# A change to a kernel

A Trainium2 kernel in Tile for eight cores. Each change is traced through the code before it is run; then its result is given, and at the end why.

## The inputs

From the reference program:

~~~python
kernel_name = 'mk_xattn_ffn_d2_seqx_r8_c8e7ea'
~~~

The reference program's inputs, by name, type and shape, before any split over the cores:

~~~text
x: bfloat16 [8, 128, 256]
ctx_2048: bfloat16 [8, 128, 256]
L0_xattn_ssm_kernel: bfloat16 [16, 256]
L0_xattn_D: bfloat16 [16]
L0_ffn_Wr: bfloat16 [256, 8]
L0_ffn_Wg: bfloat16 [8, 256, 256]
L0_ffn_Wu: bfloat16 [8, 256, 256]
L0_ffn_Wd: bfloat16 [8, 256, 256]
L1_xattn_theta_w: bfloat16 [64, 128]
L1_xattn_theta_b: bfloat16 [64]
L1_xattn_phi_w: bfloat16 [64, 128]
L1_xattn_phi_b: bfloat16 [64]
L1_xattn_g_w: bfloat16 [64, 128]
L1_xattn_g_b: bfloat16 [64]
L1_xattn_ln_gamma: bfloat16 [64, 256]
L1_xattn_ln_beta: bfloat16 [64, 256]
L1_xattn_out_w: bfloat16 [128, 64]
L1_xattn_out_b: bfloat16 [128]
L1_ffn_gate_w: bfloat16 [32, 256]
L1_ffn_w11: bfloat16 [32, 128, 256]
L1_ffn_w33: bfloat16 [32, 128, 256]
L1_ffn_w22: bfloat16 [32, 256, 128]
L1_ffn_sw1: bfloat16 [256, 256]
L1_ffn_sw2: bfloat16 [256, 256]
L1_ffn_sw3: bfloat16 [256, 256]
~~~

## The kernel

This version passes the check below.

~~~python
from concourse import mybir
import concourse.bass as bass
from concourse.kernels.custom_comms import mesh
A = mybir.ActivationFunctionType
O = mybir.AluOpType
X = mybir.AxisListType.X
BF = mybir.dt.bfloat16
HF = mybir.dt.float16
F32 = mybir.dt.float32
G = [list(range(8))]
S8 = ("core_a", "core_b", "hbm")
def input_shard_spec():
    r = {n: (S8, None, None) for n in ("x", "ctx_2048", "L1_ffn_w11", "L1_ffn_w33", "L1_ffn_w22")}
    for n in ("L1_ffn_sw1", "L1_ffn_sw3", "L1_ffn_sw2"):
        r[n] = (S8, None)
    return r
def kernel(tc, ins, outs):
    nc = tc.nc
    E = mybir.EngineType
    with tc.tile_pool(name="sb", bufs=1) as sb, tc.tile_pool(name="wk", bufs=2) as wk, tc.tile_pool(
        name="ps", bufs=2, space=bass.MemoryType.PSUM
    ) as ps, tc.tile_pool(name="acc", bufs=1, space=bass.MemoryType.PSUM) as accp, tc.tile_pool(
        name="dr", bufs=1, space=bass.MemoryType.DRAM
    ) as dr:
        wallA = sb.tile([128, 8, 4, 4, 128], BF, name="wallA")
        wallB = sb.tile([128, 8, 4, 256], BF, name="wallB")
        wallS = sb.tile([128, 8, 192], BF, name="wallS")
        every = sb.tile([128, 8, 256], BF, name="every")
        with tc.collective(
            replica_groups=G, shared_outs=[wallA[:], wallB[:], wallS[:], every[:]], sems=11
        ) as co, tc.manual_schedule(engines={E.PE, E.Activation, E.Pool, E.DVE, E.SP}):
            body(tc, ins, outs, sb, wk, ps, accp, dr, wallA, wallB, wallS, every, co)
W1 = 2
W3 = (2, 0, 0, 0, 0, 0, 2, 4)
def body(tc, ins, outs, sb, wk, ps, accp, dr, wallA, wallB, wallS, every, co):
    nc = tc.nc
    V, S, P, T = nc.vector, nc.scalar, nc.gpsimd, nc.tensor
    ld = nc.sync.dma_start
    cnt = [0]
    def mtile(shape, dt, tag="m"):
        cnt[0] += 1
        return ps.tile(shape, dt, name=f"pm{cnt[0]}", tag=tag)
    def sbt(name, shape, dt):
        return sb.tile(shape, dt, name=name)
    ssm = ins["L0_xattn_ssm_kernel"]
    pad = dr.tile([2, 256], BF, name="pad")
    s_ap, p_ap = ssm[:, :], pad[:, :]
    ctx = sbt("ctx", [128, 256], BF)
    ld(ctx[:], ins["ctx_2048"][0])
    x0 = sbt("x0", [128, 256], BF)
    ld(x0[:], ins["x"][0])
    TT = sbt("TT", [128, 16, 256], BF)
    def loadTT(lo, hi):
        ld(TT[:, lo:hi, :], bass.AP(s_ap.tensor, s_ap.offset + lo * 256 - 127, [[1, 128], [256, hi - lo], [1, 256]]))
    loadTT(8, 12)
    ld(pad[:, :], ssm[0:1, :].to_broadcast([2, 256]))
    loadTT(12, 16)
    loadTT(1, 4)
    loadTT(4, 8)
    ld(TT[:, 0, :], bass.AP(p_ap.tensor, p_ap.offset + 129, [[1, 128], [1, 256]]))
    raw = {}
    for n in ("w11", "w33", "w22"):
        raw[n] = sbt("raw" + n, [128, 4 * 256], BF)
    def ownload(n):
        ld(raw[n][:].rearrange("p (e d) -> p e d", e=4), ins["L1_ffn_" + n].rearrange("e i d -> i e d"))
    ownload("w11")
    ownload("w33")
    wr = sbt("wr", [128, 2, 8], BF)
    ld(wr[:], ins["L0_ffn_Wr"].rearrange("(c p) e -> p c e", p=128))
    Wg, Wu, Wd = (sbt(n, [128, 8, 2, 256], BF) for n in ("Wg", "Wu", "Wd"))
    shst = sbt("shst", [128, 256], BF)
    thg = sbt("thg", [128, 128], BF)
    small = [(shst[k * 32 : k * 32 + 32, :], ins["L1_ffn_" + n][:, :]) for k, n in enumerate(("sw1", "sw3", "sw2", "gate_w"))]
    small += [(thg[k * 64 : k * 64 + 64, :], ins["L1_xattn_" + n][:, :]) for k, n in enumerate(("theta_w", "g_w"))]
    gamma, beta = sbt("gamma", [128, 128], BF), sbt("beta", [128, 128], BF)
    for t, n in ((gamma, "L1_xattn_ln_gamma"), (beta, "L1_xattn_ln_beta")):
        for c in range(2):
            small.append((t[c * 64 : c * 64 + 64, :], ins[n][:, c * 128 : c * 128 + 128]))
    phn = sbt("phn", [64, 128], BF)
    outw = sbt("outw", [128, 2, 64], BF)
    ow_ap = ins["L1_xattn_out_w"][:, :]
    more = [
        (phn[:], ins["L1_xattn_phi_w"][:, :]),
        (outw[:], bass.AP(ow_ap.tensor, ow_ap.offset, [[64, 128], [0, 2], [1, 64]])),
    ]
    sm = {}
    for n in ("theta_b", "phi_b"):
        sm[n] = sbt(n, [128, 1], BF)
        V.memset(sm[n][:], 0.0)
        more.append((sm[n][64:128, :], ins["L1_xattn_" + n][:].unsqueeze(1)))
    outbr, gbr = sbt("outbr", [128, 128], BF), sbt("gbr", [128, 64], BF)
    V.memset(outbr[:], 0.0)
    V.memset(gbr[:], 0.0)
    more.append((outbr[0:1, :], ins["L1_xattn_out_b"][:].unsqueeze(0)))
    more.append((gbr[0:1, :], ins["L1_xattn_g_b"][:].unsqueeze(0)))
    small[6:6] = more
    def some(n):
        for _ in range(n):
            ld(*small.pop(0))
    for lo, hi in ((0, 4), (4, 6), (6, 8)):
        for t, n in ((Wg, "L0_ffn_Wg"), (Wu, "L0_ffn_Wu")):
            ld(t[:, lo:hi], ins[n][lo:hi].rearrange("e (c p) i -> p e c i", p=128))
            some((hi - lo) // 2)
    for lo, hi in ((0, 4), (4, 6), (6, 8)):
        ld(Wd[:, lo:hi], ins["L0_ffn_Wd"][lo:hi].rearrange("e (c p) i -> p e c i", p=128))
        some((hi - lo) // 2)
    ld(
        raw["w22"][:].rearrange("p (e c i) -> p e c i", e=4, c=2),
        ins["L1_ffn_w22"].rearrange("e (c p) i -> p e c i", p=128),
    )
    while small:
        ld(*small.pop(0))
    ident = sbt("ident", [128, 128], BF)
    P.memset(ident[:], 1.0)
    P.affine_select(ident[:], ident[:], pattern=[[-1, 128]], compare_op=O.is_equal, fill=0.0, base=0, channel_multiplier=1)
    msk = sbt("msk", [128, 128], BF)
    P.memset(msk[:], 1.0)
    P.affine_select(msk[:], msk[:], pattern=[[1, 128]], compare_op=O.is_ge, fill=0.0, base=-127, channel_multiplier=1)
    Dc = sbt("Dc", [128, 1], BF)
    P.dma_start(Dc[:], ins["L0_xattn_D"][:].unsqueeze(1).to_broadcast([16, 8]))
    bd = sbt("bd", [128, 16, 8], BF)
    P.memset(bd[:], 1.0)
    P.affine_select(bd[:], bd[:], pattern=[[-8, 16], [0, 8]], compare_op=O.is_ge, fill=0.0, base=0, channel_multiplier=1)
    P.affine_select(bd[:], bd[:], pattern=[[8, 16], [0, 8]], compare_op=O.is_ge, fill=0.0, base=7, channel_multiplier=-1)
    mhalf = sbt("mhalf", [128, 1], F32)
    V.memset(mhalf[:], -0.5)
    fz = sbt("fz", [128, 512], BF)
    V.memset(fz[:], 0.5)
    onesr = sbt("onesr", [128, 256], BF)
    V.memset(onesr[:], 1.0)
    smT = sbt("smT", [128, 256], BF)
    V.memset(smT[:, 0:64], 0.0)
    ws = sbt("ws", [128, 128], BF)
    V.memset(ws[:, 32:128], 0.0)
    def warm(t, n):
        for _ in range(n):
            T.matmul(t[:], fz[:, 0:128], fz[:], start=True, stop=True, skip_group_check=True)
    def warm1(t):
        T.matmul(t[:, 0:256], fz[:, 0:128], fz[:, 0:256], start=True, stop=True, skip_group_check=True)
    epsc = sbt("epsc", [128, 2], F32)
    V.memset(epsc[:], 0.0)
    V.memset(epsc[:, 1:2], 128e-5)
    onesF = sbt("onesF", [128, 128], F32)
    V.memset(onesF[:], 1.0 / 16384.0)
    dmy = sbt("dmy", [128, 4], F32)
    S.activation(dmy[:, 0:1], mhalf[:], A.Silu)
    identh = sbt("identh", [128, 128], HF)
    V.tensor_copy(identh[:], ident[:])
    ident256 = sbt("ident256", [128, 128], BF)
    V.tensor_scalar(ident256[:], ident[:], 256.0, None, op0=O.mult)
    identF = sbt("identF", [128, 128], F32)
    V.tensor_copy(identF[:], ident[:])
    ident16 = sbt("ident16", [128, 128], BF)
    V.tensor_scalar(ident16[:], ident[:], 16.0, None, op0=O.mult)
    def lnstats(src, k):
        st = sbt(f"st{k}", [128, 6], F32)
        V.bn_stats(st[:], src)
        mv = sbt(f"mv{k}", [128, 2], F32)
        V.bn_aggr(mv[:], st[:])
        rs = sbt(f"rs{k}", [128, 1], F32)
        V.tensor_scalar(mv[:, 1:2], mv[:, 1:2], 1e-5, None, op0=O.add)
        P.tensor_tensor(rs[:], mv[:, 1:2], mhalf[:], op=O.pow)
        return mv, rs
    def center(src, mv, k):
        xc = sbt(f"xc{k}", [128, 256], HF)
        V.tensor_scalar(xc[:], src, mv[:, 0:1], None, op0=O.subtract)
        return xc
    def normT(xc, rs, k):
        dgr = sbt(f"dgr{k}", [128, 128], HF)
        V.tensor_scalar(dgr[:], identh[:], rs[:], None, op0=O.mult)
        d = [sbt(f"xnT{k}{c}", [128, 128], HF) for c in range(2)]
        for c in range(2):
            pt = mtile([128, 128], F32)
            T.matmul(pt[:], xc[:, c * 128 : (c + 1) * 128], dgr[:], start=True, stop=True)
            (V.tensor_copy if c == 0 else S.copy)(d[c][:], pt[:])
        return d
    def transpose2(src, name, copy):
        pt = mtile([128, 2, 128], HF)
        for c in range(2):
            T.transpose(pt[:, c, :], src[:, c * 128 : (c + 1) * 128], identh[:])
        d = sbt(name, [128, 2, 128], HF)
        copy(d[:], pt[:])
        return d
    wt = accp.tile([128, 512], F32, name="wt", tag="acc2")
    warm(wt, 3)
    crev = sbt("crev", [128, 2, 128], BF)
    V.tensor_copy(crev[:, 0, :], ctx[:, 127::-1])
    V.tensor_copy(crev[:, 1, :], ctx[:, 255:127:-1])
    ctp = mtile([128, 2, 128], F32)
    for c in range(2):
        T.matmul(ctp[:, c, :], crev[:, c, :], ident[:], start=True, stop=True)
    ctxT = sbt("ctxT", [128, 2, 128], HF)
    S.mul(ctxT[:], ctp[:], 0.25)
    q = sbt("q", [128, 256], HF)
    kv = [sbt(f"kv{c}", [128, 16, 8, 8], HF) for c in range(2)]
    def mkkv(e, c, hf):
        cc = ctxT[:, c, hf * 64 : hf * 64 + 64].rearrange("p (h i) -> p h i", i=8)
        e.tensor_tensor(
            kv[c][:, hf * 8 : hf * 8 + 8],
            cI[:, c] if hf else cc.unsqueeze(3).to_broadcast([128, 8, 8, 8]),
            cc.unsqueeze(2).to_broadcast([128, 8, 8, 8]),
            op=O.mult,
        )
    def mask(e, lo, hi):
        e.tensor_tensor(
            TT[:, lo:hi, 0:128], TT[:, lo:hi, 0:128], msk[:].unsqueeze(1).to_broadcast([128, hi - lo, 128]), op=O.mult
        )
    cI = sbt("cI", [128, 2, 8, 8, 8], HF)
    for c in range(2):
        S.copy(
            cI[:, c],
            ctxT[:, c, 64:128].rearrange("p (h i) -> p h i", i=8).unsqueeze(3).to_broadcast([128, 8, 8, 8]),
        )
    st0 = sbt("st0", [128, 6], F32)
    V.bn_stats(st0[:], x0[:])
    mv0 = sbt("mv0", [128, 2], F32)
    V.bn_aggr(mv0[:], st0[:])
    V.tensor_scalar(mv0[:, 1:2], mv0[:, 1:2], 1e-5, 256.0, op0=O.add, op1=O.mult)
    rq = sbt("rq", [128, 1], F32)
    P.tensor_tensor(rq[:], mv0[:, 1:2], mhalf[:], op=O.pow)
    mkkv(P, 0, 0)
    mask(V, 8, 12)
    mkkv(V, 0, 1)
    V.tensor_scalar(q[:], x0[:], mv0[:, 0:1], rq[:], op0=O.subtract, op1=O.mult)
    mkkv(V, 1, 1)
    mask(V, 12, 16)
    mask(V, 1, 4)
    mask(V, 4, 8)
    mkkv(P, 1, 0)
    mask(P, 0, 1)
    bdD = sbt("bdD", [128, 128], BF)
    P.tensor_tensor(bdD[:], bd[:].rearrange("p a b -> p (a b)"), Dc[:].to_broadcast([128, 128]), op=O.mult)
    wq = sbt("wq", [128, 256], HF)
    P.tensor_tensor(wq[:], ctx[:], q[:], op=O.mult)
    warm(wt, 5)
    qT = transpose2(q, "qT", S.copy)
    xr = accp.tile([128, 256], F32, name="xr", tag="acc")
    T.matmul(xr[:], ident[:], x0[:], start=True, stop=False, skip_group_check=True)
    prod = sbt("prod", [128, 2, 16, 8, 8], HF)
    yts = {}
    for hf in (1, 0):
        for lc in range(2):
            yt = mtile([128, 8, 8, 8], F32, tag="g" if lc == 0 else "u")
            for h in (1, 2, 3, 4, 5, 6, 7, 0):
                hh = hf * 8 + h
                o = yt[:, h].rearrange("p i j -> p (i j)")
                r0 = kv[0][:, hh].rearrange("p i j -> p (i j)")
                r1 = kv[1][:, hh].rearrange("p i j -> p (i j)")
                if lc == 0:
                    T.matmul(o, TT[:, hh, 0:128], r0, start=True, stop=True)
                else:
                    T.matmul(o, TT[:, hh, 128:256], r0, start=True, stop=False)
                    T.matmul(o, TT[:, hh, 0:128], r1, start=False, stop=True)
            qv = qT[:, lc, hf * 64 : hf * 64 + 64].rearrange("p (h i) -> p h i", i=8)
            if lc == 1:
                ye = sbt(f"ye{hf}", [128, 8, 8, 8], HF)
                S.copy(ye[:], yt[:])
                yt = ye
            yts[hf, lc] = yt, qv
    dps = mtile([128, 256], F32)
    T.matmul(dps[:], bdD[:], wq[:], start=True, stop=True)
    for hf, lc, lo, hi in ((1, 0, 0, 8), (0, 0, 0, 8), (1, 1, 0, 8), (0, 1, 0, 4), (0, 1, 4, 8)):
        yt, qv = yts[hf, lc]
        V.tensor_tensor(
            prod[:, lc, hf * 8 : hf * 8 + 8, :, lo:hi],
            yt[:, :, :, lo:hi],
            qv[:, :, lo:hi].unsqueeze(2).to_broadcast([128, 8, 8, hi - lo]),
            op=O.mult,
        )
    dt_ = sbt("dt_", [128, 256], HF)
    V.tensor_tensor(dt_[:], dps[:], ctx[:], op=O.mult)
    owz = sbt("owz", [128, 2, 128], BF)
    P.memset(owz[:], 0.0)
    ownA = sbt("ownA", [128, 4, 4, 128], BF)
    ownB = sbt("ownB", [128, 4, 256], BF)
    def owntr(k, tag):
        pt = mtile([128, 4, 128], BF, tag=tag)
        for w in range(2):
            for dc in range(2):
                o = k * 256 + dc * 128
                T.transpose(pt[:, w * 2 + dc, :], raw[("w11", "w33")[w]][:, o : o + 128], ident[:])
        S.copy(ownA[:, k], pt[:])
    owntr(0, "g")
    for lc in range(2):
        for i in range(8):
            T.matmul(
                xr[:, lc * 128 : lc * 128 + 128],
                prod[:, lc].rearrange("p h j i -> p (h j) i")[:, :, i],
                ident256[:],
                start=False,
                stop=(i == 7),
                skip_group_check=True,
            )
    T.matmul(xr[:], ident16[:], dt_[:], start=False, stop=True, skip_group_check=True)
    mv1, rs1 = lnstats(xr[:], 1)
    xc1 = center(xr[:], mv1, 1)
    owntr(1, "u")
    owntr(2, "g")
    owntr(3, "u")
    warm(wt, W1)
    xn1T = normT(xc1, rs1, 1)
    def bcast(dst, src_, k, pat):
        co.remote_dma_broadcast_einops(dst, src_, remote_sem=co.sems[k], repeat=pat)
        co.wait_inc(co.sems[k], 16, acquire=[dst])
    def bcastA(k):
        bcast(wallA[:, :, 2 * k : 2 * k + 2], ownA[:, 2 * k : 2 * k + 2], k, "R p k a f -> S p R k a f")
    lp = mtile([128, 8], F32)
    for c in range(2):
        T.matmul(lp[:], xn1T[c][:], wr[:, c, :], start=(c == 0), stop=(c == 1))
    def up0(e2, mid=None):
        pts = []
        for W, tag in ((Wg, "g"), (Wu, "u")):
            pt = mtile([128, 2, 2, 128], F32, tag=tag)
            pts.append(pt)
            for e in range(2):
                for c in range(2):
                    for hc in range(2):
                        T.matmul(
                            pt[:, c, e, :],
                            W[:, e2 * 2 + e, hc, c * 128 : c * 128 + 128],
                            xn1T[hc][:],
                            start=(hc == 0),
                            stop=(hc == 1),
                        )
            if tag == "g" and mid:
                mid()
        return pts
    lg = lp
    m8 = sbt("m8", [128, 8], F32)
    V.max(m8[:], lg[:])
    nb = sbt("nb", [128, 1], F32)
    V.tensor_scalar(nb[:], m8[:, 0:1], m8[:, 1:2], -0.5, op0=O.add, op1=O.mult)
    th0 = sbt("th0", [128, 8], F32)
    S.activation(th0[:], lg[:], A.Tanh, bias=nb[:])
    sel = sbt("sel", [128, 8], F32)
    V.tensor_scalar(sel[:], lg[:], m8[:, 1:2], 0.5, op0=O.is_ge, op1=O.mult)
    c0 = sbt("c0", [128, 8], HF)
    V.scalar_tensor_tensor(c0[:], th0[:], 1.0, sel[:], op0=O.add, op1=O.mult)
    cb0 = sbt("cb0", [128, 8, 128], BF)
    fl = lambda t: t[:].rearrange("p c e t -> p c (e t)")
    def silu0(gp, up, evac):
        sg = wk.tile([128, 2, 2, 128], BF, name="sg", tag="sg")
        S.activation(sg[:], gp[:], A.Silu)
        if evac:
            us = wk.tile([128, 2, 2, 128], HF, name="us", tag="us")
            S.copy(us[:], up[:])
            up = us
        return sg, up
    def act0c(sg):
        V.tensor_scalar(sg[:], sg[:], 7.0, -7.0, op0=O.min, op1=O.max)
    def act0m(su):
        hu = wk.tile([128, 2, 2, 128], BF, name="hu", tag="hu")
        V.tensor_tensor(hu[:], su[0][:], su[1][:], op=O.mult)
        return hu
    def act0b(hu, e2, eng):
        cbv = cb0[:, e2 * 2 : e2 * 2 + 2, :].rearrange("p e t -> p (e t)").unsqueeze(1).to_broadcast([128, 2, 256])
        hc_ = sbt(f"hc_{e2}", [128, 2, 2, 128], BF)
        eng.tensor_tensor(fl(hc_), fl(hu), cbv, op=O.mult)
        return hc_
    def down0(e2, hc_):
        for e in range(2):
            for c in range(2):
                T.matmul(
                    xr[:],
                    hc_[:, c, e, :],
                    Wd[:, e2 * 2 + e, c, :],
                    start=False,
                    stop=(e2 == 3 and e == 1 and c == 1),
                    skip_group_check=True,
                )
    def cbc0(qd):
        cp = mtile([128, 4, 128], F32)
        for e in range(4):
            T.matmul(cp[:, e, :], c0[:, qd * 4 + e : qd * 4 + e + 1].to_broadcast([128, 128]), ident[:], start=True, stop=True)
        cps.append(cp)
    cps = []
    def cbe(qd, cp):
        cp(cb0[:, qd * 4 : qd * 4 + 4, :], cps[qd][:])
    p0 = up0(0)
    sg0 = silu0(*p0, True)
    p1 = up0(1, mid=lambda: cbc0(0))
    cbc0(1)
    act0c(sg0[0])
    m0 = act0m(sg0)
    sg1 = wk.tile([128, 2, 2, 128], BF, name="sg", tag="sg")
    S.activation(sg1[:], p1[0][:], A.Silu)
    us1 = wk.tile([128, 2, 2, 128], HF, name="us", tag="us")
    S.copy(us1[:], p1[1][:])
    cbe(0, S.copy)
    sg1 = (sg1, us1)
    act0c(sg1[0])
    cbe(1, V.tensor_copy)
    m1 = act0m(sg1)
    h0 = act0b(m0, 0, V)
    h1 = act0b(m1, 1, P)
    p2 = up0(2)
    sg2 = silu0(*p2, True)
    act0c(sg2[0])
    m2 = act0m(sg2)
    p3 = up0(3)
    sg3 = silu0(*p3, True)
    act0c(sg3[0])
    h2 = act0b(m2, 2, V)
    S.activation(dmy[:, 1:2], mhalf[:], A.Exp)
    m3 = wk.tile([128, 2, 2, 128], BF, name="hu", tag="hu")
    h3 = sbt("hc_3", [128, 2, 2, 128], BF)
    for e in range(2):
        V.tensor_tensor(m3[:, :, e, :], sg3[0][:, :, e, :], sg3[1][:, :, e, :], op=O.mult)
    for e in range(2):
        V.tensor_tensor(
            h3[:, :, e, :], m3[:, :, e, :], cb0[:, 6 + e, :].unsqueeze(1).to_broadcast([128, 2, 128]), op=O.mult
        )
    down0(0, h0)
    down0(1, h1)
    down0(2, h2)
    down0(3, h3)
    hold = sbt("hold", [128, 3], BF)
    P.tensor_copy(hold[:, 2:3], h3[:, 0, 0, 0:1])
    bcastA(0)
    mv2, rs2 = lnstats(xr[:], 2)
    xc2 = center(xr[:], mv2, 2)
    shp = mtile([128, 2, 128], BF)
    for dc in range(2):
        T.transpose(shp[:, dc, :], shst[:, dc * 128 : dc * 128 + 128], ident[:])
    smp = mtile([128, 320], BF)
    T.transpose(smp[:, 0:128], thg[:], ident[:])
    T.transpose(smp[:, 128:192], phn[:], ident[:64, :64])
    T.transpose(smp[:, 192:320], outw[:].rearrange("p c l -> p (c l)"), ident[:])
    ownS = sbt("ownS", [128, 192], BF)
    gaT = sbt("gaT", [128, 2, 32], BF)
    S.copy(smT[:, 64:256], smp[:, 0:192])
    S.copy(
        ownS[:].rearrange("p (f a w) -> p a w f", a=2, w=3), shp[:, :, 0:96].rearrange("p a (w f) -> p a w f", f=32)
    )
    S.copy(gaT[:], shp[:, :, 96:128])
    for c in range(2):
        S.copy(owz[c * 64 : c * 64 + 64, c, :], smp[c * 64 : c * 64 + 64, 192:320])
    bcast(wallS[:], ownS[:], 3, "R p f -> S p R f")
    bcastA(1)
    wt3 = accp.tile([128, 512], F32, name="wt3", tag="acc2")
    warm1(wt3)
    warm1(wt3)
    thp = mtile([128, 256], F32, tag="u")
    T.matmul(thp[:], smT[:, 0:128], ctx[:], start=True, stop=True)
    theta = sbt("theta", [128, 256], HF)
    S.activation(theta[:], thp[:], A.Identity, bias=sm["theta_b"][:])
    pgT = sbt("pgT", [128, 128], HF)
    V.tensor_scalar(pgT[:], smT[:, 128:256], rs2[:], None, op0=O.mult)
    warm(wt3, W3[0])
    phi = sbt("phi", [128, 256], HF)
    phps = []
    for c in range(2):
        php = mtile([128, 128], F32)
        T.matmul(php[:], pgT[:], xc2[:, c * 128 : c * 128 + 128], start=True, stop=True)
        phps.append(php)
    V.tensor_scalar(phi[:, 0:128], phps[0][:], sm["phi_b"][:], None, op0=O.add)
    S.activation(phi[:, 128:256], phps[1][:], A.Identity, bias=sm["phi_b"][:])
    gxp = mtile([128, 2, 64], F32, tag="g")
    for c in range(2):
        T.matmul(gxp[:, c, :], xc2[:, c * 128 : c * 128 + 128], pgT[:, 0:64], start=True, stop=False)
        T.matmul(gxp[:, c, :], onesr[:, 0:128], gbr[:], start=False, stop=True)
    gx = sbt("gx", [128, 2, 65], HF)
    P.memset(gx[:, :, 64:65], 1.0)
    S.copy(gx[:, :, 0:64], gxp[:])
    scps = []
    for c in range(2):
        scp = mtile([128, 256], F32, tag="u")
        T.matmul(scp[:], theta[:, c * 128 : c * 128 + 128], phi[:], start=True, stop=True)
        scps.append(scp)
    stps = []
    for c in range(2):
        stp = mtile([128, 2, 128], F32, tag="g")
        for sc in range(2):
            T.matmul(
                stp[:, sc, :], phi[:, sc * 128 : sc * 128 + 128], theta[:, c * 128 : c * 128 + 128],
                start=(sc == 0), stop=False, skip_group_check=True,
            )
        stps.append(stp)
    nmx = sbt("nmx", [128, 2], BF)
    for c in range(2):
        V.tensor_reduce(nmx[:, c : c + 1], scps[c][:], axis=X, op=O.max, negate=True)
    pT = sbt("pT", [128, 2, 2, 128], BF)
    for c in range(2):
        for sc in range(2):
            T.matmul(
                stps[c][:, sc, :], nmx[:, c : c + 1].to_broadcast([128, 128]), ident[:],
                start=False, stop=True, skip_group_check=True,
            )
        S.activation(pT[:, c], stps[c][:], A.Exp)
    rsm = sbt("rsm", [128, 2], F32)
    tt = sbt("tt", [128, 2, 64], HF)
    sq = sbt("sq", [128, 4], F32)
    junk = sbt("junk", [128, 2, 64], F32)
    mmp = mtile([128, 2], F32, tag="u")
    T.matmul(mmp[:], onesF[:], epsc[:], start=True, stop=False)
    ttps = []
    for c in range(2):
        ttp = mtile([128, 65], F32)
        for sc in range(2):
            T.matmul(ttp[:], pT[:, c, sc, :], gx[:, sc, :], start=(sc == 0), stop=(sc == 1))
        V.reciprocal(rsm[:, c : c + 1], ttp[:, 64:65])
        ttps.append(ttp)
    S.activation(tt[:, 0, :], ttps[0][:, 0:64], A.Copy, scale=rsm[:, 0:1], accum_out=sq[:, 0:1])
    V.scalar_tensor_tensor(
        tt[:, 1, :], ttps[1][:, 0:64], rsm[:, 1:2], onesr[:, 0:64], op0=O.mult, op1=O.mult, accum_out=sq[:, 2:3]
    )
    S.activation(junk[:, 0, :], tt[:, 0, :], A.Square, accum_out=sq[:, 1:2])
    V.scalar_tensor_tensor(
        junk[:, 1, :], tt[:, 1, :], 1.0, tt[:, 1, :], op0=O.mult, op1=O.mult, accum_out=sq[:, 3:4]
    )
    T.matmul(xr[:], ident[:], ctx[:], start=False, stop=False, skip_group_check=True)
    T.matmul(xr[:], outbr[:], onesr[:], start=False, stop=False, skip_group_check=True)
    S.activation(dmy[:, 2:3], mhalf[:], A.Silu)
    warm(wt3, W3[4])
    ttf = tt[:].rearrange("p c l -> p (c l)")
    warm(wt3, W3[5])
    for c in range(2):
        T.matmul(mmp[:], onesF[:], sq[:, c * 2 : c * 2 + 2], start=False, stop=(c == 1))
    tx = mtile([128, 128], HF)
    T.transpose(tx[:], ttf, identh[:])
    pt = mtile([128, 4, 256], BF, tag="g")
    for k in range(4):
        for c in range(2):
            o = k * 256 + c * 128
            T.transpose(pt[:, k, c * 128 : c * 128 + 128], raw["w22"][:, o : o + 128], ident[:])
    warm(wt3, W3[6])
    ngm = sbt("ngm", [128, 1], F32)
    V.tensor_scalar(ngm[:], mmp[:, 0:1], -1.0, None, op0=O.mult)
    vv = sbt("vv", [128, 1], F32)
    V.scalar_tensor_tensor(vv[:], ngm[:], mmp[:, 0:1], mmp[:, 1:2], op0=O.mult, op1=O.add)
    lrs = sbt("lrs", [128, 1], F32)
    P.tensor_tensor(lrs[:], vv[:], mhalf[:], op=O.pow)
    S.copy(ownB[:], pt[:])
    bcast(wallB[:, :, 0], ownB[:, 0], 2, "R p f -> S p R f")
    z = sbt("z", [128, 128], F32)
    V.scalar_tensor_tensor(z[:], tx[:], ngm[:], gamma[:], op0=O.add, op1=O.mult)
    z2 = sbt("z2", [128, 128], BF)
    V.scalar_tensor_tensor(z2[:], z[:], lrs[:], beta[:], op0=O.mult, op1=O.add)
    hr = sbt("hr", [128, 128], BF)
    V.tensor_scalar(hr[:], z2[:], 0.0, None, op0=O.max)
    for c in range(2):
        T.matmul(xr[:, c * 128 : c * 128 + 128], owz[:, c, :], hr[:], start=False, stop=True, skip_group_check=True)
    mv3, rs3 = lnstats(xr[:], 3)
    xc3 = center(xr[:], mv3, 3)
    warm(wt3, W3[7])
    xn3T = normT(xc3, rs3, 3)
    gtp = mtile([128, 32], F32)
    for c in range(2):
        T.matmul(gtp[:], xn3T[c][:], gaT[:, c, :], start=(c == 0), stop=(c == 1))
    wS = wallS[:].rearrange("p r (f k) -> p (r f) k", k=6)
    gp = mtile([128, 4, 128], F32, tag="g")
    up = mtile([128, 4, 128], F32, tag="u")
    for wi, pt in ((0, gp), (1, up)):
        for e in range(2):
            for dc in range(2):
                T.matmul(
                    pt[:, e, :], wS[:, e * 128 : e * 128 + 128, dc * 3 + wi], xn3T[dc][:], start=(dc == 0), stop=(dc == 1)
                )
    th1 = sbt("th1", [128, 32], F32)
    S.activation(th1[:], gtp[:], A.Tanh, scale=0.5)
    gm = sbt("gm", [128, 8], F32)
    gv = gtp[:].rearrange("p (g k) -> p g k", k=4)
    V.tensor_reduce(gm[:], gv, axis=X, op=O.max)
    gs = sbt("gs", [128, 8], F32)
    V.max(gs[:], gm[:])
    sig = sbt("sig", [128, 32], F32)
    V.tensor_scalar(sig[:], th1[:], 0.5, 0.50000006, op0=O.mult, op1=O.add)
    pen = sbt("pen", [128, 8], F32)
    V.tensor_scalar(pen[:], gm[:], gs[:, 3:4], -1e30, op0=O.is_lt, op1=O.mult)
    ml = sbt("ml", [128, 32], F32)
    V.tensor_tensor(
        ml[:].rearrange("p (g k) -> p g k", k=4), gv, pen[:].unsqueeze(2).to_broadcast([128, 8, 4]), op=O.add
    )
    sgs = sbt("sgs", [128, 2, 128], BF)
    S.activation(sgs[:], gp[:, 0:2, :], A.Silu)
    hsh = sbt("hsh", [128, 2, 128], BF)
    V.tensor_tensor(hsh[:], sgs[:], up[:, 0:2, :], op=O.mult)
    t8 = sbt("t8", [128, 8], F32)
    V.max(t8[:], ml[:])
    wsum = sbt("wsum", [128, 1], F32)
    rk = lambda t: t[:].rearrange("p (r k) -> p r k", k=4)
    V.scalar_tensor_tensor(
        ws[:, 0:32].rearrange("p (k r) -> p r k", r=8), rk(ml), t8[:, 5:6], rk(sig), op0=O.is_ge, op1=O.mult, accum_out=wsum[:]
    )
    y1 = [accp.tile([128, 128], F32, name="y1", tag="acc2")]
    hh = []
    def up1(gi, mid=None):
        k, r0 = gi // 2, (gi % 2) * 4
        gp = mtile([128, 4, 128], F32, tag="g")
        up = mtile([128, 4, 128], F32, tag="u")
        for wi, pt in ((0, gp), (2, up)):
            if wi == 2 and mid:
                mid()
            for e in range(4):
                for dc in range(2):
                    T.matmul(pt[:, e, :], wallA[:, r0 + e, k, wi + dc, :], xn3T[dc][:], start=(dc == 0), stop=(dc == 1))
        return gp, up
    def silu1(gp):
        sg = wk.tile([128, 4, 128], BF, name="sg4", tag="sg4")
        S.activation(sg[:], gp[:], A.Silu)
        return sg
    def mul1(gi, sg, up):
        hu = sbt(f"hu4_{gi}", [128, 4, 128], BF)
        V.tensor_tensor(hu[:], sg[:], up[:], op=O.mult)
        return hu
    def cmul1(gi, hu):
        hc_ = sbt(f"hc4_{gi}", [128, 4, 128], BF)
        V.tensor_tensor(hc_[:], hu[:], cb[:, gi * 4 : gi * 4 + 4, :], op=O.mult)
        hh.append(hc_)
    def down1(gi):
        k, r0 = gi // 2, (gi % 2) * 4
        last = gi == 7
        for d, e in [(d, e) for d in range(2) for e in range(4)] if last else [(d, e) for e in range(4) for d in range(2)]:
            T.matmul(
                y1[d][:],
                hh[gi][:, e, :],
                wallB[:, r0 + e, k, d * 128 : d * 128 + 128],
                start=(gi == 0 and e == 0),
                stop=(last and e == 3),
            )
    pp = up1(0)
    sgc = silu1(pp[0])
    hus = []
    cd = dr.tile([32, 128], BF, name="cd")
    c1T = sbt("c1T", [32, 128], BF)
    cb = sbt("cb", [128, 32, 128], BF)
    def routing():
        ctp1 = mtile([128, 128], F32)
        T.matmul(ctp1[:], ws[:], ident[:], start=True, stop=True)
        S.copy(c1T[:], ctp1[0:32, :])
        ld(cd[:, :], c1T[:])
        cda = cd[:, :]
        for h in range(4):
            ld(cb[:, h * 8 : h * 8 + 8, :], bass.AP(cda.tensor, cda.offset + h * 1024, [[0, 128], [128, 8], [1, 128]]))
    def bcastB(k, after):
        if after is not None:
            P.tensor_copy(hold[:, k - 1 : k], after)
        bcast(wallB[:, :, k], ownB[:, k], (7, 8, 10)[k - 1], "R p f -> S p R f")
    for gi in range(8):
        nx = up1(gi + 1) if gi < 7 else None
        if gi == 0:
            routing()
        hus.append(mul1(gi, sgc, pp[1]))
        if gi == 0:
            rw = sbt("rw", [128, 1], F32)
            V.reciprocal(rw[:], wsum[:])
            V.tensor_scalar(rw[:], rw[:], 2.5, None, op0=O.mult)
        if gi == 1:
            bcastB(1, hus[1][:, 0, 0:1])
            bcastB(2, cb[:, 0, 0:1])
            bcastB(3, None)
        if gi >= 5:
            cmul1(gi - 5, hus[gi - 5])
        if nx:
            sgc = silu1(nx[0])
        pp = nx
    for c in range(2):
        T.matmul(xr[:], hsh[:, c, :], wS[:, :, c * 3 + 2], start=False, stop=(c == 1), skip_group_check=True)
    x3s = sbt("x3s", [128, 256], F32)
    S.copy(x3s[:], xr[:])
    y1.append(mtile([128, 128], F32))
    for gi in range(8):
        if gi >= 3:
            cmul1(gi, hus[gi])
        down1(gi)
    x4 = sbt("x4", [128, 256], BF)
    for d in range(2):
        o = slice(d * 128, d * 128 + 128)
        V.scalar_tensor_tensor(x4[:, o], y1[d][:], rw[:], x3s[:, o], op0=O.mult, op1=O.add)
    cuts = ((0, 16), (16, 48), (48, 88), (88, 128))
    for h, (a, b) in enumerate(cuts):
        bcast(every[a:b], x4[a:b, :], (4, 5, 6, 9)[h], "R p f -> S p R f")
    ov = outs[0].rearrange("b p l -> p b l")
    for a, b in cuts:
        ld(ov[a:b], every[a:b])
~~~

## The check

Each version is built for the chip and then run in the instruction-level simulator with its race detector on. The run must end, and the outputs must be finite and agree with the reference within bounds. A version can fail by a data race, a semaphore race, a deadlock, NaN or inf, wrong values, a read of memory that it has not written, or a refusal by the build. The simulator fills memory that was never written with NaN and refuses most reads of bytes that still belong to an earlier tile. Tile gives a tile its slot at its first write; tiles of one tag take their slots in the order in which the code first writes them, while other ready work may be reordered; a deadlock over slots is found when the kernel is built.

## Change 1, to the kernel above

~~~diff
--- before.py
+++ after.py
@@ -158,8 +158,7 @@
         mv = sbt(f"mv{k}", [128, 2], F32)
         V.bn_aggr(mv[:], st[:])
         rs = sbt(f"rs{k}", [128, 1], F32)
-        V.tensor_scalar(mv[:, 1:2], mv[:, 1:2], 1e-5, None, op0=O.add)
-        P.tensor_tensor(rs[:], mv[:, 1:2], mhalf[:], op=O.pow)
+        P.scalar_tensor_tensor(rs[:], mv[:, 1:2], 1e-5, mhalf[:], op0=O.add, op1=O.pow)
         return mv, rs
     def center(src, mv, k):
         xc = sbt(f"xc{k}", [128, 256], HF)
@@ -455,6 +454,8 @@
         phps.append(php)
     V.tensor_scalar(phi[:, 0:128], phps[0][:], sm["phi_b"][:], None, op0=O.add)
     S.activation(phi[:, 128:256], phps[1][:], A.Identity, bias=sm["phi_b"][:])
+    nbeta = sbt("nbeta", [128, 128], BF)
+    P.tensor_scalar(nbeta[:], beta[:], -1.0, None, op0=O.mult)
     gxp = mtile([128, 2, 64], F32, tag="g")
     for c in range(2):
         T.matmul(gxp[:, c, :], xc2[:, c * 128 : c * 128 + 128], pgT[:, 0:64], start=True, stop=False)
@@ -511,6 +512,8 @@
     T.matmul(xr[:], ident[:], ctx[:], start=False, stop=False, skip_group_check=True)
     T.matmul(xr[:], outbr[:], onesr[:], start=False, stop=False, skip_group_check=True)
     S.activation(dmy[:, 2:3], mhalf[:], A.Silu)
+    for c in range(2):
+        T.matmul(xr[:, c * 128 : c * 128 + 128], owz[:, c, :], beta[:], start=False, stop=False, skip_group_check=True)
     warm(wt3, W3[4])
     ttf = tt[:].rearrange("p c l -> p (c l)")
     warm(wt3, W3[5])
@@ -524,20 +527,18 @@
             o = k * 256 + c * 128
             T.transpose(pt[:, k, c * 128 : c * 128 + 128], raw["w22"][:, o : o + 128], ident[:])
     warm(wt3, W3[6])
+    nvv = sbt("nvv", [128, 1], F32)
+    V.tensor_scalar(nvv[:], mmp[:, 0:1], mmp[:, 0:1], mmp[:, 1:2], op0=O.mult, op1=O.subtract)
     ngm = sbt("ngm", [128, 1], F32)
     V.tensor_scalar(ngm[:], mmp[:, 0:1], -1.0, None, op0=O.mult)
-    vv = sbt("vv", [128, 1], F32)
-    V.scalar_tensor_tensor(vv[:], ngm[:], mmp[:, 0:1], mmp[:, 1:2], op0=O.mult, op1=O.add)
     lrs = sbt("lrs", [128, 1], F32)
-    P.tensor_tensor(lrs[:], vv[:], mhalf[:], op=O.pow)
+    P.scalar_tensor_tensor(lrs[:], nvv[:], -1.0, mhalf[:], op0=O.mult, op1=O.pow)
     S.copy(ownB[:], pt[:])
     bcast(wallB[:, :, 0], ownB[:, 0], 2, "R p f -> S p R f")
     z = sbt("z", [128, 128], F32)
     V.scalar_tensor_tensor(z[:], tx[:], ngm[:], gamma[:], op0=O.add, op1=O.mult)
-    z2 = sbt("z2", [128, 128], BF)
-    V.scalar_tensor_tensor(z2[:], z[:], lrs[:], beta[:], op0=O.mult, op1=O.add)
     hr = sbt("hr", [128, 128], BF)
-    V.tensor_scalar(hr[:], z2[:], 0.0, None, op0=O.max)
+    V.scalar_tensor_tensor(hr[:], z[:], lrs[:], nbeta[:], op0=O.mult, op1=O.max)
     for c in range(2):
         T.matmul(xr[:, c * 128 : c * 128 + 128], owz[:, c, :], hr[:], start=False, stop=True, skip_group_check=True)
     mv3, rs3 = lnstats(xr[:], 3)
~~~

### Trace

1. Hunks, in order.
 - `lnstats`: the DVE add of `1e-5` into `mv[:, 1:2]` is removed. The Pool `tensor_tensor` pow becomes `P.scalar_tensor_tensor(rs[:], mv[:, 1:2], 1e-5, mhalf[:], op0=O.add, op1=O.pow)`. It touches `mv{k}` and `rs{k}` for k = 1, 2, 3.
 - New `nbeta` [128,128] BF, written by a Pool `tensor_scalar` from `beta`.
 - Two new matmuls of `owz[:, c, :]` by `beta[:]` into `xr[:, c*128 : c*128+128]`, start=False, stop=False.
 - `vv` is replaced by `nvv` [128,1] F32, computed by DVE from `mmp`; `lrs` becomes a Pool `scalar_tensor_tensor`.
 - `z2` is removed; `hr` is now one DVE `scalar_tensor_tensor` with op1=max against `nbeta`.
 No semaphore, PSUM tag or pool changes.

2. `lnstats`, value. The old form gives (var + 1e-5)^(-0.5). The new form is (in0 op0 scalar) op1 in1 = (var + 1e-5)^mhalf, and `V.memset(mhalf[:], -0.5)` makes that the same number. Operand order matters for pow: the old call had `mv` as base and `mhalf` as exponent, and the new one keeps the first result as base. The same convention already fits `V.scalar_tensor_tensor(c0[:], th0[:], 1.0, sel[:], op0=O.add, op1=O.mult)`.

3. `lnstats`, readers of `mv[:, 1:2]`. Does anything still expect eps in that column? `center` reads `mv[:, 0:1]` only, `normT` reads `rs`, and `pgT` reads `rs2[:]`. The name `mv0` belongs to the separate first LayerNorm, which keeps its own add with the factor 256. The removed add leaves no reader behind.

4. `lnstats`, order. `V.bn_aggr(mv[:], st[:])` writes on DVE and Pool reads, a dependency on a tracked tile. Formerly Pool waited on the DVE add; now it waits on `bn_aggr`. `center` reads the other column, both reads, so there is no conflict with Pool. DVE reads of `rs` wait for Pool's completion as before.

5. `lnstats`, legality on Pool. All operands are in SBUF: `mv`, `mhalf` and `rs` are F32 [128,1] from partition 0. The rule that GpSimd cannot touch PSUM is met. Is a scalar-tensor-tensor form with pow accepted on this engine? The Trainium skill does not say which ALU forms Pool takes beyond naming some. The printed code shows pow accepted by a Pool `tensor_tensor`, but no Pool `scalar_tensor_tensor`. This stays open as a risk of refusal, with no line establishing one.

6. `nbeta`, who writes `beta`? `beta` is filled by two loads in `small`, rows c*64 to c*64+63 from columns c*128 to c*128+127, so all 128 partitions and 128 columns are covered. `while small: ld(*small.pop(0))` drains the list on SP early in the program. `nbeta` is issued on Pool after `bcast(wallS...)` and `bcastA(1)`, and waits for those loads; the SP loads wait on nothing that Pool produces later. Negation of BF is exact. Pool's next instruction is `P.memset(gx[:, :, 64:65], 1.0)`, on another tile. No cycle appears.

7. `nbeta` space. It takes 256 bytes per partition, the amount `z2` (BF [128,128]) gave up. `nvv` takes the place of `vv`. The total is unchanged.

8. The beta matmuls, operands. `owz` is zeroed by `P.memset(owz[:], 0.0)` and then filled by `S.copy(owz[c * 64 : c * 64 + 64, c, :], ...)`. Those copies come before `theta` on the ACT queue, long before this PE point. So `owz[:, 0]` has weights in partitions 0..63 and zeros in 64..127, and `owz[:, 1]` the converse. Both operands are BF with K=128, and the output is 128 F32 columns within `xr`'s bank.

9. The beta matmuls, layout. Is `beta` arranged as `hr` is? `tt` is [128, 2, 64] and its transpose `tx` has partition c*64+l by 128 tokens. `gamma` is loaded with the same split as `beta` and multiplies `tx` elementwise, so the three share a layout. For c=0, rows 0..63 of `beta` go to columns 0..127 of `xr`; for c=1, rows 64..127 go to columns 128..255. That is the existing `hr` projection's mapping.

10. The beta matmuls, accumulation. Could they overwrite instead of add? The first `xr` matmul, `T.matmul(xr[:], ident[:], x0[:], start=True, ...)`, sets all 256 columns. `xr` alone uses tag "acc", so no other start=True clears its bits: the warm-ups write `wt` and `wt3`, and two live tiles do not share a bank. By the Trainium skill's PSUM page, start=False adds where the bit is set. `skip_group_check=True` is given, as for the two `xr` matmuls just above.

11. The beta matmuls, hazard with readers. `lnstats(xr[:], 2)` and `center(xr[:], mv2, 2)` read `xr` on DVE. The `ident`/`ctx` accumulation precedes the new pair on PE and already waits for these reads. The next reader is `lnstats(xr[:], 3)`, after the `hr` matmuls. The extra term is therefore neither seen too early nor missed.

12. `nvv`, value. (mmp0 * mmp0) - mmp1 = mean² - (E[x²] + 1e-5). The eps enters through `epsc[:, 1:2]` = 128e-5: onesF sums 128 rows, giving 128 * 128e-5 / 16384 = 1e-5. Thus nvv = -(var + eps). `lrs` = (nvv * -1)^(-0.5), positive base. The old vv = -mean*mean + E' is the same quantity.

13. `nvv`, legality. One tensor input from PSUM and two pointer scalars from PSUM. The Trainium skill's PSUM page allows one PSUM tensor input and says that pointer scalars do not count; its VectorE page requires both scalars to share a dtype, and both are F32. All start at partition 0, so no quadrant issue arises. `lrs` reads `nvv` and `mhalf`, both SBUF, so Pool does not touch PSUM; this moves the PSUM read onto DVE. `mmp` stays live through `ngm`, the next DVE instruction.

14. `hr`, algebra. relu(a + b) = max(a, -b) + b with a = z*lrs and b = beta. `hr` = max(z*lrs, nbeta), and the missing + b is supplied by owz^T·beta in `xr`. The sum is exactly the former product apart from BF rounding: `z2` was rounded to BF before, and `hr` is rounded to BF now. `lrs` is an F32 pointer scalar, and `nbeta` is a BF SBUF tensor beside F32 `z`. `hr` still covers all rows, and the final `owz` matmuls are unchanged.

15. Removed names. `vv` and `z2` have no further use in the listing; `nvv`, `nbeta` and `ngm` are all defined before use.

16. Weighing. The riskiest new data access is the beta projection into `xr`; it is closed by the single start=True on `xr` and the PE order after the `ctx` accumulation. The algebra closes exactly, space is neutral, and no wait was lost. The remaining doubt is whether the build takes a Pool `scalar_tensor_tensor` with pow; no printed line refuses it. The forecast is a pass, with refusal by the build as the next likeliest result.

Verdict before the run: it passes the check (chance of passing: 69 in 100).

### Result

The version was refused by the build.

~~~text
ValueError: I-365: Engine Pool is invalid for TensorScalarPtr instruction. Must be DVE. A scalar_tensor_tensor runs only on the Vector engine (DVE), and the compiler refuses the program. Use nc.vector.scalar_tensor_tensor
~~~

## Trying a fix

Step 5 left this open. I-365 names a `scalar_tensor_tensor` on Pool, which must be DVE; the `rs` line of `lnstats` has that form, and so does the `lrs` line. A repair needs instructions Pool accepts: `tensor_scalar` for the add or negation, then the `tensor_tensor` pow the passing kernel used.

~~~diff
--- before.py
+++ after.py
@@ -159,5 +159,6 @@
         V.bn_aggr(mv[:], st[:])
         rs = sbt(f"rs{k}", [128, 1], F32)
-        P.scalar_tensor_tensor(rs[:], mv[:, 1:2], 1e-5, mhalf[:], op0=O.add, op1=O.pow)
+        P.tensor_scalar(rs[:], mv[:, 1:2], 1e-5, None, op0=O.add)
+        P.tensor_tensor(rs[:], rs[:], mhalf[:], op=O.pow)
         return mv, rs
     def center(src, mv, k):
@@ -533,5 +534,6 @@
     V.tensor_scalar(ngm[:], mmp[:, 0:1], -1.0, None, op0=O.mult)
     lrs = sbt("lrs", [128, 1], F32)
-    P.scalar_tensor_tensor(lrs[:], nvv[:], -1.0, mhalf[:], op0=O.mult, op1=O.pow)
+    P.tensor_scalar(lrs[:], nvv[:], -1.0, None, op0=O.mult)
+    P.tensor_tensor(lrs[:], lrs[:], mhalf[:], op=O.pow)
     S.copy(ownB[:], pt[:])
     bcast(wallB[:, :, 0], ownB[:, 0], 2, "R p f -> S p R f")
~~~

No `scalar_tensor_tensor` is left on Pool. The values are unchanged: `rs` gets (var + 1e-5)^-0.5 and `lrs` gets (-nvv)^-0.5, with a positive base. Each in-place pair works on one [128, 1] column, partition by partition, and adds no tile. The main risk is that Pool `tensor_scalar` is refused as well; `nbeta` already depends on that form. The DVE line for `nvv` has also not yet been built. Chance of passing: 85 in 100.

The patched version passed the check.

The run confirms that the build takes the Pool `tensor_scalar` and `tensor_tensor` pairs, and that the outputs stay within bounds; the patched version was not run on a chip. The patch cures the fault. It gives up the single-instruction fusion for `rs` and `lrs`, each now two Pool instructions, but keeps the DVE add out of `lnstats`, and keeps `nvv`, `nbeta`, the `beta` matmuls and the fused `hr`.

## Why change 1 failed

The rule that decides the case comes from the message: a `scalar_tensor_tensor` runs only on the Vector engine. Shapes, memories and arithmetic play no part in it. Before the change these lines were safe because the step ahead of each pow, the eps add or the computation of `vv`, stood on DVE, and Pool got only a two-input `tensor_tensor`.

On a chip. The build refuses this version, so no program exists and nothing reaches a chip.

The trace in hindsight. Step 5 met the deciding place and left it: "This stays open as a risk of refusal, with no line establishing one." Step 16 then forecast a pass, treating the open question as the smaller chance. Step 13 checked `lrs` only for PSUM ("both SBUF, so Pool does not touch PSUM") and never asked whether the engine takes the instruction. Its remark that "this moves the PSUM read onto DVE" is also false: in the starting kernel `vv` and `ngm` already read `mmp` on DVE, and the Pool pow read only `vv` and `mhalf`, both in SBUF.

The printed code gave a hint. Every `scalar_tensor_tensor` in the starting kernel, `c0`, `tt`, `junk`, `vv`, `z`, `z2`, the one into `ws` and `x4`, is on `V`. Wherever Pool needed pow, the arithmetic before it (the eps add for `rs`, the eps add and scaling for `rq`, the variance `vv` for `lrs`) stood on DVE ahead of a Pool `tensor_tensor`. That pattern shows a split and does not prove the rule; it should have weighed more than a form no printed line used on Pool.

Step 7 is right on space. Steps 8 to 11 and 14, on the `beta` term, and step 12, on the values of `nvv`, fit the run of the patched version, which keeps those lines.

To carry over. When a change fuses two instructions into a `scalar_tensor_tensor`, check that it stays on the Vector engine: the build refuses it on Pool, even with all operands in SBUF and with an op that a Pool `tensor_tensor` accepts.
